# A change to a kernel

A Trainium2 kernel in raw Bass. Each change is traced through the code before it is run; then its result is given, and at the end why.

## The inputs

From the reference program:

~~~python
kernel_name = 'mk_vit_tower_d2_tok_img256_r4_e4b103'
~~~

The reference program's inputs, by name, type and shape:

~~~text
x: float32 [4, 3, 224, 224]
L0_tok_ln1_g: float32 [192]
L0_tok_ln1_b: float32 [192]
L0_tok_W1: float32 [192, 64]
L0_tok_b1: float32 [64]
L0_tok_ln2_g: float32 [64]
L0_tok_ln2_b: float32 [64]
L0_tok_Wp1: float32 [64, 64]
L0_tok_bp1: float32 [64]
L0_tok_lnp_g: float32 [64]
L0_tok_lnp_b: float32 [64]
L0_tok_Wp2: float32 [64, 64]
L0_tok_bp2: float32 [64]
L0_attn_wq: float32 [64, 64]
L0_attn_wk: float32 [64, 64]
L0_attn_wv: float32 [64, 64]
L0_attn_wa: float32 [64, 128]
L0_attn_wg: float32 [64, 64]
L0_attn_wo: float32 [64, 64]
L0_attn_gn_weight: float32 [64]
L0_attn_gn_bias: float32 [64]
L0_attn_bias: float32 [64]
L0_ffn_sW1: float32 [64, 64]
L0_ffn_sb1: float32 [64]
L0_ffn_sW2: float32 [64, 128]
L0_ffn_sb2: float32 [128]
L0_ffn_sW3: float32 [128, 64]
L0_ffn_sb3: float32 [64]
L0_ffn_eW1: float32 [4, 64, 128]
L0_ffn_eb1: float32 [4, 128]
L0_ffn_eW2: float32 [4, 128, 64]
L0_ffn_eb2: float32 [4, 64]
L0_ffn_eW3: float32 [4, 64, 64]
L0_ffn_eb3: float32 [4, 64]
L0_ffn_gW: float32 [64, 4]
L0_ffn_gb: float32 [4]
L1_attn_Q: float32 [8, 32, 64]
L1_attn_K: float32 [8, 32, 64]
L1_attn_VO: float32 [8, 64, 64]
L1_ffn_router_w: float32 [8, 64]
L1_ffn_w1: float32 [8, 64, 64]
L1_ffn_b1: float32 [8, 64]
L1_ffn_w2: float32 [8, 64, 64]
L1_ffn_b2: float32 [8, 64]
~~~

## The kernel

This version passes the check below. Parts that the changes do not touch are left out, as marked.

~~~python
from contextlib import ExitStack
import numpy as np
import concourse.bass as bass
from concourse import mybir
from concourse.alu_op_type import AluOpType as ALU
F32 = mybir.dt.float32
F32R = mybir.dt.float32r
ACT = mybir.ActivationFunctionType
AX = mybir.AxisListType
B, C, IMG, PS = 4, 3, 224, 8
NP = IMG // PS
TOK = NP * NP
HALF = TOK // 2
HCOL = NP // 2
D = 64
FEAT = C * PS * PS
KF = FEAT // 2
REP = 3
EPS = 1e-5
T = 112
NT = TOK // T
REST = HALF % T
OROWS = D + REST
HEADS, R = 8, 32
# ... lines 25 to 29 left out
E0, E1 = 4, 8
PAIRS = E1 // 2
GT = 98
NGT = HALF // GT
NQ = 2 * NGT
HROWS = 98
OJ, OC = 2, HCOL // 2
KT = 128
# ... lines 38 to 41 left out
class Tally:
    def __init__(self, start=0):
        self.n, self.reg = start, 0
    def one(self):
        self.n += 1
        return 1
# ... lines 48 to 52 left out
    before = {t: t.n for t in per}
# ... lines 54 to 72 left out
def columns(table):
    at, out = 0, {}
# ... lines 75 to 78 left out
COLS_A, WIDTH_A = columns(TABLE_A)
EARLY_A = COLS_A["wp1_t"][0]
COLS_B, WIDTH_B = columns(TABLE_B)
def build(nc, x, table_a, table_b, out):
    ctx = ExitStack()
    with ctx:
        def sem(name):
            return ctx.enter_context(nc.semaphore(name))
        def sb(stack, name, shape, dt=F32):
            return stack.enter_context(nc.sbuf_tensor(name, shape, dt))
# ... lines 89 to 96 left out
        masks = sb(ctx, "masks", [KT, 4])
        mx = sb(ctx, "mx", [T, 2, 2, NT])
        mxf = sb(ctx, "mxf", [T, NT])
        mhl = sb(ctx, "mhl", [T, 2 * NT], F32R)
        mT = sb(ctx, "mT", [2 * NT, T], F32R)
# ... lines 102 to 109 stand in the diff
        wp1g = sb(reg1, "wp1g", [128, 128])
        wp2c = sb(reg1, "wp2c", [128, 128])
        woyc = sb(reg1, "woyc", [128, 128])
        b1c = sb(reg1, "b1c", [128, 1])
        biasc = sb(reg1, "biasc", [128, 3])
# ... lines 115 to 124 left out
        h2 = sb(reg1, "h2", [128, E0 // 2, 2, HALF])
        sb(reg1, "high_keys", [128, 1664])
        gate0 = Gate(lambda n, shape, dt=F32: sb(reg1, n, shape, dt), E0)
        s1 = sb(reg1, "s1", [128, HALF])
# ... lines 129 to 135 stand in the diff
        QKL = sb(reg1, "QKL", [128, 2, B * 2, TOK], F32R)
        reg2 = ExitStack()
        wa = sb(reg2, "wa", [128, WIDTH_A])
        XF = sb(reg2, "XF", [D, B, TOK])
        sq = sb(reg2, "sq", [128, B, HALF])
        rs = sb(reg2, "rs", [128, HALF])
        reg2.close()
        reg2 = ExitStack()
# ... lines 144 to 150 stand in the diff
        zi = sb(reg2, "zi", [OROWS, NT])
        part = sb(reg2, "part", [OROWS, 3, NT * D])
        whole = sb(reg2, "OUT", [128, B, NT * D])
        OUT = whole[0:OROWS, :, :]
        Qs = sb(reg2, "Qs", [HROWS, 4, TOK], F32R)
# ... lines 156 to 158 left out
        XL = [whole[0:D, 3, b * KT:(b + 1) * KT] if b < B - 1 else whole[0:D, 1, B * D:B * D + KT] for b in range(B)]
        left_hi = sb(reg2, "left_hi", [KT, B, D], F32R)
        VL = sb(reg2, "VL", [KT, B, 2 * D], F32R)
        reg2.close()
        reg1.close()
# ... lines 164 to 172 stand in the diff
        Y = sb(reg1, "Y", [128, B, HALF])
        OT = sb(reg1, "OT", [OJ * NP, B, 2, OC * D])
        reg1.close()
        P = ctx.enter_context(nc.psum_tensor("P", [128, 8, 512], F32))
        def bank(n, w=HALF):
            return P[:, n, 0:w]
        def A(name, rows=128):
            lo, hi = COLS_A[name]
            return wa[0:rows, lo:hi]
        def Bt(name, rows=128):
            lo, hi = COLS_B[name]
            return wb[0:rows, lo:hi]
        def col(name, n=0, rows=128):
            lo = COLS_A[name][0] + n
# ... lines 187 to 194 left out
        vec_step, act_step = sem("vec_step"), sem("act_step")
        pair_full, pair_done, turned_full, turned_done = sem("pair_full"), sem("pair_done"), sem("turned_full"), sem("turned_done")
# ... lines 197 to 199 left out
        eps_set, woy_ready, sel0_ready, sel1_ready = sem("eps_set"), sem("woy_ready"), sem("sel0_ready"), sem("sel1_ready")
# ... lines 201 to 211 left out
        logits_full, expo_in, expo_out, gates_ready = (sem("logits_full"), sem("expo_in"), sem("expo_out"),
                                                       sem("gates_ready"))
        hid_full, hid_done = sem("hid_full"), sem("hid_done")
        wbc_full, wbc_done, moe_full = sem("wbc_full"), sem("wbc_done"), sem("moe_full")
        qk_full, qk_hi, qk_lo = sem("qk_full"), sem("qk_hi"), sem("qk_lo")
        qk_raw, pool_hi, qk_split = sem("qk_raw"), sem("pool_hi"), sem("qk_split")
# ... lines 218 to 221 left out
        masks_set, left_step, left_ready = sem("masks_set"), sem("left_step"), sem("left_ready")
        z_hi, z_ready, keys_left = sem("z_hi"), sem("z_ready"), sem("keys_left")
# ... lines 224 to 228 left out
        added, summed, join_full = sem("added"), sem("summed"), sem("join_full")
# ... lines 230 to 238 left out
        RAW = [(b, n) for b in range(B) for n in range(4) if b or n >= 2]
# ... lines 240 to 246 left out
        EARLY, LAST = range(B - 1), B - 1
        FIRST_ROUND = MOE1 + 2
        LAST_BANK, ROWS_BANKS = 4, (6, 5, 6, 4)
# ... lines 250 to 279 left out
        WBC_BANKS = (5, 6)
        def hidden_pair(m):
            return 2 * (m % 2) if m < AHEAD else 0
        def gate_pair(m):
            return 0 if m > AHEAD + PAIRS and m % 2 else 2
# ... lines 285 to 292 left out
        def score_bank(j):
            return SCORE_BANK + j % RING
# ... lines 295 to 320 left out
        rows = out.rearrange("b (k i h j cd) d -> b i k h j (cd d)", k=REP, i=NP, h=2, j=OJ)
# ... lines 322 to 327 left out
        def _(sync):
# ... lines 329 to 341 left out
            def fill_stacks(i, s, queries=0, keys=0):
                rows = slice(s * R, (s + 1) * R)
# ... lines 344 to 404 left out
        def _(scalar):
            scalar.dma_start(wa[:, 0:EARLY_A], table_a[:, 0:EARLY_A]).then_inc(wa_in, 16)
            steps = Tally()
# ... lines 408 to 441 left out
            def rstd(dst, variance, small):
                nc.scalar.activation(dst, variance, ACT.Ln, bias=small).then_inc(act_step, steps.one())
                scalar.wait_ge(act_step, steps.now())
                nc.scalar.activation(dst, dst, ACT.Exp, scale=-0.5).then_inc(rstd_ready, 1)
            def norm(S):
                if S != TOK2:
                    nc.scalar.preload_act_table_set(LN_EXP)
                for b in range(B):
# ... lines 450 to 452 left out
                    rows = state[:, b, :] if S == TOK2 else xhat[:, b, :] if S == MOE0 else rows_bank(S, b)
# ... lines 454 to 479 left out
            def hidden(key, dst, func, bias=None, rows=128, width=HALF):
                k = HID[key]
                scalar.wait_ge(hid_full, k + 1)
                nc.scalar.activation(dst, P[0:rows, k % 4, 0:width], func, **({} if bias is None else dict(bias=bias)))\
                  .then_inc(hid_done, 1)
            for b in range(B + 1):
                c = b - 1
                if b >= 1:
# ... lines 488 to 494 left out
                    for h in range(2):
                        hidden(("s2", c, h), s2[:, h, :], ACT.Relu, col("sb2"))
                if b < B:
# ... lines 498 to 504 stand in the diff
                            if (b, e, h) in ((0, 1, 1), (0, 3, 0)):
                                exponents(e // 2)
# ... lines 507 to 516 left out
            def project_raw(b, n):
                q, g = QK_ORDER[n]
                m = RAW.index((b, n))
                for h in range(2):
                    scalar.wait_ge(qk_full, 8 * b + 2 * n + h + 1)
                    nc.scalar.activation(QKL[:, q, 2 * b + g, h * HALF:(h + 1) * HALF].bitcast(F32),
                                         bank(raw_banks(m)[h]), ACT.Copy).then_inc(qk_raw, 1)
            def values_out(b):
# ... lines 525 to 528 left out
                nc.scalar.activation(left[:, b, 0:D - 1], P[0:KT, XV_BANK, NK * D:NK * D + D - 1], ACT.Copy).then_inc(xv_done, 1)
# ... lines 530 to 539 left out
            def max_rows(i, s, place):
                n, at = place
                scalar.wait_ge(turn_full, 4 * i + s + 1)
                nc.scalar.activation(mT[:, :], P[0:2 * NT, n, at:at + T], ACT.Copy).then_inc(turn_done, 1)
            for j in range(LEAD):
                if j == 8:
                    max_rows(0, 0, FIRST_ROWS)
                for kind, *at in BETWEEN.get(j, ()):
                    if kind == "qk":
                        project_raw(*at)
                    else:
                        values_out(*at)
# ... lines 552 to 565 stand in the diff
                if not first:
                    scalar.wait_ge(proj_full, n)
                nc.scalar.activation(CT[:, :], bank(CTX_BANK), ACT.Copy).then_inc(ctx_done, 1)
            def half_distance(k):
                n = slice(0, NROWS) if k == 0 else slice(NROWS, None)
                scalar.wait_ge(expo_in, 4 + k)
                nc.scalar.activation(gate1.e21[:, n], gate1.d21[:, n], ACT.Tanh, scale=-0.5).then_inc(expo_out, 1)
# ... lines 573 to 595 left out
            def gelu(m):
                scalar.wait_ge(pair_full, m + 1)
                n = hidden_pair(m)
                nc.scalar.activation(g1[:, m // PAIRS, m % PAIRS, :, :], P[:, n:n + 2, 0:HALF], ACT.Gelu,
                                     bias=Bt("mb1")[:, m % PAIRS:m % PAIRS + 1]).then_inc(pair_done, 1)
# ... lines 601 to 608 left out
            def rows_out_of(b, part):
                c0, c1 = OUT_PARTS[part]
                scalar.wait_ge(out_full, 2 * b + part + 1)
                nc.scalar.activation(OT[:, b, :, :].rearrange("p h (c d) -> p h c d", d=D)[:, :, c0:c1, :],
                                     P[0:OJ * NP, block_bank(b, part), 0:(c1 - c0) * 128].rearrange("p (c h d) -> p h c d", h=2, d=D),
                                     ACT.Copy).then_inc(out_done, 1)
# ... lines 615 to 618 left out
            for b in range(1, B):
                for part in range(2):
                    rows_out_of(b, part)
                store(scalar, b, 1, BY_ACT[b, 1])
        @block.gpsimd
        def _(pool):
            pool.wait_ge(t0_done, GROUPS)
            nc.gpsimd.memset(gate0.wsp[:, :, :].bitcast(F32), 0.0).then_inc(rows0_cleared, 1)
            for m, (b, n) in enumerate(RAW):
                for q, g in (QK_ORDER[n],):
                    for h in range(2):
                        k = 2 * m + h
                        cols = (slice(None), q, 2 * b + g, slice(h * HALF, (h + 1) * HALF))
                        pool.wait_ge(qk_raw, k + 1)
                        nc.gpsimd.tensor_copy(QKH[cols], QKL[cols].bitcast(F32)).then_inc(pool_hi, 1)
                        pool.wait_ge(pool_hi, k + 1)
                        nc.gpsimd.tensor_tensor(QKL[cols], QKL[cols].bitcast(F32), QKH[cols].bitcast(F32), ALU.subtract)\
                          .then_inc(qk_split, 1)
            def add_head(b, h):
                pool.wait_ge(proj_done, HEADS * b + h + 1)
                if h == 0:
                    nc.gpsimd.tensor_copy(OUT[:, b, :], part[:, 0, :]).then_inc(added, 1)
                else:
                    pool.wait_ge(added, HEADS * b + h)
                    nc.gpsimd.tensor_tensor(OUT[:, b, :], OUT[:, b, :], part[:, h % HG % 3, :], ALU.add).then_inc(added, 1)
            def left_operands():
                pool.wait_ge(xv_done, B)
                pool.wait_ge(masks_set, 1)
                nc.gpsimd.memset(left[:, :, D - 1:D], 1.0).then_inc(left_step, 1)
                pool.wait_ge(left_step, 1)
                nc.gpsimd.tensor_copy(left_hi[:, :, :], left[:, :, :]).then_inc(left_step, 1)
                pool.wait_ge(left_step, 2)
                nc.gpsimd.tensor_tensor(left_lo[:, :, :], left[:, :, :], left_hi[:, :, :].bitcast(F32), ALU.subtract).then_inc(left_step, 1)
# ... lines 652 to 654 left out
                pool.wait_ge(left_step, 5)
                nc.gpsimd.tensor_tensor(left[:, :, :], left[:, :, :], left_lo[:, :, :], ALU.add).then_inc(left_step, 1)
                pool.wait_ge(left_step, 6)
                for h in range(2):
                    nc.gpsimd.tensor_scalar(VL[:, :, h * D:(h + 1) * D], left[:, :, :], masks[:, 2 + h:3 + h], None, ALU.mult)\
                      .then_inc(left_ready, 1)
            def split_left(n):
# ... lines 662 to 671 stand in the diff
                pool.wait_ge(slot_in[s], 96 * (i + 1))
                nc.gpsimd.tensor_copy(Ks[:, s, TOK:TOK + KT].rearrange("p (c k) -> p c k", k=LEFT),
                                      Ks[:, s, NK * KT:TOK].bitcast(F32).unsqueeze(1).broadcast_to([HROWS, COPIES, LEFT])).then_inc(keys_left, 1)
            for n in range(2):
                last_keys(n)
            left_operands()
            split_left(0)
            for n in range(NH - 3):
                last_keys(n + 2)
                split_left(n + 1)
                add_head(n // HEADS, n % HEADS)
            last_keys(NH - 1)
            split_left(NH - 2)
            pool.wait_ge(join_full, 1)
            nc.gpsimd.memset(gate1.wsp[:, :, :].bitcast(F32), 0.0).then_inc(rows_cleared, 1)
            add_head(B - 1, HEADS - 3)
# ... lines 688 to 696 left out
        def _(pe):
            def mm(dst, lhsT, rhs, start=True, stop=True, **more):
                return nc.tensor.matmul(dst, lhsT, rhs, start=start, stop=stop, **more)
# ... lines 700 to 733 left out
            def norm(S, source=None, count=None, meanwhile=None):
# ... lines 735 to 746 left out
                for b in range(B):
                    if S != TOK2:
                        pe.wait_ge(copied, B * (S - POOL3) + b + 1)
                    rows = slice(b * R, (b + 1) * R)
# ... lines 751 to 782 left out
            def token_rows(b):
# ... lines 784 to 787 left out
                mm(main_bank(GATE, b), A("wp2"), act[:, b, :]).then_inc(main_full, 1)
            norm(GATE, meanwhile=token_rows)
            for b in range(B):
                pe.wait_ge(normed, 4 * GATE + b + 1)
                mm(bank(b), A("wg"), act[:, b, :]).then_inc(main_full, 1)
# ... lines 793 to 811 left out
            def bank_of(key, first):
# ... lines 813 to 816 left out
                elif k < size:
                    pe.wait_ge(h_ready, B)
# ... lines 819 to 825 stand in the diff
            ew3 = A("ew3").rearrange("p (e n) -> p e n", e=E0 // 2)
            sw2 = A("sw2").rearrange("p (h n) -> p h n", h=2)
            ew1 = A("ew1").rearrange("p (e n) -> p e n", e=E0)
            def shared_first(b):
                mm(bank(bank_of(("s1", b), 0)), A("sw1"), xhat[:, b, :]).then_inc(hid_full, 1)
            def first_layer(b, amid=None):
                for e in range(E0):
                    if e == ROWS_AT and amid is not None:
                        amid()
                    for h in range(2):
                        n, rows = bank_of(("l1", b, e, h), 0), slice(h * D, (h + 1) * D)
                        mm(bank(n), ew1[rows, e, :], xhat[rows, b, :]).then_inc(hid_full, 1)
# ... lines 838 to 844 left out
            def rows_of(b):
                if b == 0:
                    pe.wait_ge(gates_ready, 1)
                gate_rows(bank_of(("wT", b), 0), gate0.wsp, b, hid_full)
# ... lines 849 to 855 stand in the diff
                for h in range(2):
                    if (b, n) in RAW:
                        m = RAW.index((b, n))
# ... lines 859 to 867 left out
                    rows = slice(h * D, (h + 1) * D)
                    mm(bank(banks[h]), qk[rows, q, g, h, :], xhat[rows, b, :]).then_inc(qk_full, 1)
            def centre(b):
# ... lines 871 to 873 left out
                mm(bank(max(4, 3 + b)), Bt("center"), H[:, b, :]).then_inc(centred, 1)
# ... lines 875 to 881 left out
            def spread_rstd(images, ready):
                pe.wait_ge(rstd_ready, ready)
                for b in images:
                    pe.wait_ge(copied, B * (ATT - POOL3) + b + 1)
                    rows = slice(b * R, (b + 1) * R)
                    mm(bank(max(4, 3 + b)), spread[rows, :], rs[rows, :]).then_inc(rstd_full, 1)
# ... lines 888 to 896 left out
            for b in range(B):
                second_layer(b, 1)
                pe.wait_ge(hid_done, HID["s1", b] + 1)
                for h in range(2):
                    rows = slice(h * D, (h + 1) * D)
                    mm(bank(bank_of(("s2", b, h), 0)), sw2[rows, h, :], s1[rows, :]).then_inc(hid_full, 1)
# ... lines 903 to 908 left out
                    first_layer(b + 1, lambda: rows_amid(b))
                else:
# ... lines 911 to 927 stand in the diff
                for m in range(E0):
                    if m == 2 and b + 1 < B:
                        second_layer(b + 1, 0)
                    pe.wait_ge(wbc_done, E0 * b + m + 1)
# ... lines 932 to 941 left out
            def turn_values(b):
# ... lines 943 to 954 left out
                mm(P[0:KT, XV_BANK, NK * D:(NK + 1) * D],
                   XL[b], Bt("ident", D)[:, 0:D]).then_inc(xv_full, 1)
# ... lines 957 to 963 left out
            def max_turn(i, s, place):
                n, at = place
                pe.wait_ge(mhl_ready, 4 * i + s + 1)
                nc.tensor.transpose(P[0:2 * NT, n, at:at + T], mhl[:, :].bitcast(F32), Bt("ident", T)[:, 0:T]).then_inc(turn_full, 1)
            def score_half(i, s, u, c, first):
# ... lines 969 to 976 left out
                if u == 0 and c == 0:
                    pe.wait_ge(keys_left, 4 * i + s + 1)
                keys = Ks[:, s, (u - 1) * KT:u * KT] if u else Ks[:, s, TOK:TOK + KT]
                mm(P[0:KT, score_bank(j), 0:HALF], keys, Qs[:, s, c * HALF:(c + 1) * HALF]).then_inc(st_full, 1)
# ... lines 981 to 1011 left out
            def join(b, n):
# ... lines 1013 to 1021 left out
                for h in range(2):
                    own = slice(h * D, h * D + REST)
# ... lines 1024 to 1028 left out
            def row_variances(images, n):
                for b in images:
                    pe.wait_ge(squared, B * MOE1 + b + 1)
                    pe.wait_ge(copied, B * (MOE1 - POOL3) + b + 1)
                    at = 0 if b == LAST else b * R
                    last = mm(P[at:at + R, n, 0:HALF], means[:, :], sqm[:, b, :])
                last.then_inc(var_full, 1)
            def spread_rows(images, n):
                pe.wait_ge(rstd_ready, FIRST_ROUND + (LAST in images))
                for b in images:
                    rows = slice(0, R) if b == LAST else slice(b * R, (b + 1) * R)
                    mm(bank(n + b % B if b != LAST else n), spread[rows, :], rsm[rows, :]).then_inc(rstd_full, 1)
            def router(images, n):
                for b in images:
                    pe.wait_ge(normed, 4 * MOE1 + b + 1)
                    at = 0 if b == LAST else b * R
                    last = mm(P[at:at + R, n, 0:HALF], Bt("router"), xhat[:, b, :])
                last.then_inc(logits_full, 1)
            def turn_router(images, n):
                rows = len(images) * R
# ... lines 1049 to 1101 left out
            pe.wait_ge(qk_raw, 2 * len(RAW))
# ... lines 1103 to 1107 left out
            def hidden_layer(m):
# ... lines 1109 to 1114 left out
                if m == B * PAIRS - PAIRS:
                    pe.wait_ge(normed, 4 * MOE1 + B)
                for h in range(2):
                    rows = slice(h * D, (h + 1) * D)
                    last = mm(bank(hidden_pair(m) + h), mw1[rows, m % PAIRS, :], xhat[rows, m // PAIRS, :])
# ... lines 1120 to 1126 stand in the diff
                if m == 0:
                    pe.wait_ge(pair_done, AHEAD)
                elif m == AHEAD + PAIRS + 1:
                    pe.wait_ge(pair_done, B * PAIRS)
                elif m > AHEAD + PAIRS + 1:
                    pe.wait_ge(gate_used, m - 1)
                else:
                    pe.wait_ge(gate_used, m)
# ... lines 1135 to 1141 stand in the diff
                if b or part:
                    pe.wait_ge(out_done, 2 * b + part if (b, part) != (LAST, 1) else 2 * b)
                c0, c1 = OUT_PARTS[part]
                for c in range(c0, c1):
                    w = OJ * NP
                    last = nc.tensor.transpose(P[0:w, block_bank(b, part), (c - c0) * 128:(c - c0 + 1) * 128], Y[:, b, c * w:(c + 1) * w],
                                               Bt("ident"))
                last.then_inc(out_full, 1)
            hidden_layer(0)
            for half in range(2):
                head_out(7, 3, False, half)
# ... lines 1153 to 1159 stand in the diff
            join(LAST, LAST_BANK)
            pe.wait_ge(turned_done, 1)
            rows_of_image(2)
# ... lines 1163 to 1169 left out
            for b in range(B):
                sums = MOE1_BANKS[b % 2]
                if b == 1:
                    pe.wait_ge(turned_done, 3)
# ... lines 1174 to 1180 stand in the diff
                        gate_of(m + 1)
                    if AHEAD + m < B * PAIRS:
                        hidden_layer(AHEAD + m)
# ... lines 1184 to 1189 left out
                    elif m == 10:
                        pe.wait_ge(gates_ready, 3)
# ... lines 1192 to 1206 left out
        def _(vector):
            steps = Tally()
            def own():
                vector.wait_ge(vec_step, steps.now())
            nc.vector.memset(eps[:, :], EPS).then_inc(eps_set, 1)
            nc.vector.memset(VB[:, :, :], 0.0).then_inc(vec_step, steps.one())
            nc.vector.memset(means[:, :], 0.0).then_inc(vec_step, steps.one())
# ... lines 1214 to 1217 left out
            def stats(g, p):
                for q in range(4):
                    nc.vector.bn_stats(bst[:, p, q, :], pixels(g, q)).then_inc(vec_step, steps.one())
# ... lines 1221 to 1224 left out
            def apply(g, p):
                vector.wait_ge(sd_ready, g + 1)
                nc.vector.reciprocal(ri[:, p, :], sd[:, p, :]).then_inc(vec_step, steps.one())
# ... lines 1228 to 1252 left out
            def split_weights(hi, lo, w):
                nc.vector.tensor_copy(hi, w).then_inc(vec_step, steps.one())
                own()
                return nc.vector.tensor_tensor(lo, w, hi.bitcast(F32), ALU.subtract)
# ... lines 1257 to 1281 left out
            def weights():
# ... lines 1283 to 1287 left out
                nc.vector.tensor_copy(biasc[:, :], P[:, 1, 128:131]).then_inc(vec_step, steps.one())
                vector.wait_ge(bias_full, 1)
                nc.vector.tensor_scalar(ycol[:, :], col("gn_w"), 0.0, col("gn_b"), ALU.mult, ALU.add).then_inc(vec_step, steps.one())
# ... lines 1291 to 1294 left out
            def later_operands():
                vector.wait_ge(vo_full, 1)
                for h in range(2):
                    part_ = slice(h * D, (h + 1) * D)
                    at = h * (D + 1)
# ... lines 1300 to 1308 stand in the diff
            for h in range(2):
                last = nc.vector.tensor_copy(spread[h * D:(h + 1) * D, :], Bt("sel1", D)[:, 0:128])
            last.then_inc(means_set, 1)
            nc.vector.tensor_reduce(masks[:, 0:2], Bt("ident").rearrange("p (g k c) -> p k g c", k=2, c=LEFT), AX.XY, ALU.add)
# ... lines 1313 to 1331 left out
            def tt(o, a, b_, op):
                nc.vector.tensor_tensor(o, a, b_, op).then_inc(vec_step, steps.one())
                own()
            def reduce(o, a, op):
                nc.vector.tensor_reduce(o, a, AX.X, op).then_inc(vec_step, steps.one())
                own()
            def copy_logits(gate, n):
                vector.wait_ge(logits_full, n)
                nc.vector.tensor_copy(gate.lt[:, :], bank(4)).then_inc(logits_out, 1)
            def gating():
                N, E = B * NGT * 2, E0
                gate, idx = gate0, A("idx0", GT).unsqueeze(1).broadcast_to([GT, N, E])
# ... lines 1344 to 1349 left out
                nc.vector.tensor_tensor(gate.dif, gate.a[:, :, :], over(gate.m), ALU.subtract).then_inc(expo_in, 1)
                vector.wait_ge(expo_in, 1)
                nc.vector.scalar_tensor_tensor(gate.s1[:, :, :], gate.dif, 0.0, idx, ALU.is_equal, ALU.mult)                  .then_inc(vec_step, steps.one())
# ... lines 1353 to 1355 left out
                nc.vector.scalar_tensor_tensor(gate.p[:, :, :], gate.s1[:, :, :], -1e30, gate.dif, ALU.mult, ALU.add)                  .then_inc(vec_step, steps.one())
                own()
                nc.vector.tensor_reduce(gate.d21, gate.p[:, :, :], AX.X, ALU.max).then_inc(expo_in, 1)
# ... lines 1359 to 1362 left out
                nc.vector.reciprocal(gate.v1[:, :], gate.v1[:, :]).then_inc(vec_step, steps.one())
                own()
                vector.wait_ge(expo_out, 2)
                nc.vector.scalar_tensor_tensor(gate.d21, gate.e21, -1.0, gate.v1[:, :], ALU.add, ALU.mult).then_inc(expo_in, 1)
# ... lines 1367 to 1370 left out
                nc.vector.tensor_scalar(gate.v1[:, :], gate.e21, 0.5, 0.5, ALU.mult, ALU.add).then_inc(vec_step, steps.one())
                nc.vector.tensor_scalar(gate.v2[:, :], gate.e21, -0.5, 0.5, ALU.mult, ALU.add).then_inc(vec_step, steps.one())
                own()
                tt(gate.s1[:, :, :], gate.s1[:, :, :], over(gate.v1), ALU.mult)
                tt(gate.s2[:, :, :], gate.s2[:, :, :], over(gate.v2), ALU.mult)
# ... lines 1376 to 1385 stand in the diff
                vector.wait_ge(wbc_full, n + 1)
                nc.vector.tensor_tensor(buf, bank(WBC_BANKS[n % 2]), buf, ALU.mult).then_inc(wbc_done, 1)
            for b in range(B):
                for e in range(E0):
# ... lines 1390 to 1417 left out
            def minus_max(i, s, turns):
                vector.wait_ge(max_done, 14 * (4 * i + s) + 14)
                nc.vector.tensor_tensor(mxf[:, :], mx[:, s % 2, 0, :], mx[:, s % 2, 1, :], ALU.max).then_inc(vec_step, steps.one())
# ... lines 1421 to 1423 left out
                nc.vector.tensor_scalar(mhl[:, 0:NT], mxf[:, :], -1.0, None, ALU.mult).then_inc(vec_step, steps.one())
                own()
                nc.vector.scalar_tensor_tensor(mhl[:, NT:2 * NT], mxf[:, :], -1.0, mhl[:, 0:NT].bitcast(F32),
                                               ALU.mult, ALU.subtract).then_inc(mhl_ready, 1)
            def divide(i, s, first=False):
                got = P[0:OROWS, OUT_BANK, 0:NT * (D + 1)].rearrange("p (t d) -> p t d", d=D + 1)
                vector.wait_ge(proj_full, 4 * i + s + 1)
                nc.vector.reciprocal(zi[:, :], got[:, :, D]).then_inc(vec_step, steps.one())
                own()
                if s == 3:
                    vector.wait_ge(added, 4 * i + 1)
                elif s == 0 and not first:
                    vector.wait_ge(added, 4 * i)
                nc.vector.tensor_tensor(part[:, s % 3, :].rearrange("p (t d) -> p t d", d=D), got[:, :, 0:D],
                                        zi[:, :].unsqueeze(2).broadcast_to([OROWS, NT, D]), ALU.mult).then_inc(proj_done, 1)
            def four_heads(i, first=False, final=False):
                for s in range(4):
# ... lines 1441 to 1455 left out
                        divide(i if s else i - 1, (s - 1) % 4, first)
                    if final and s == 2:
# ... lines 1458 to 1466 stand in the diff
            def centred_rows(b, n):
                if b in EARLY:
# ... lines 1469 to 1479 left out
            def copy_router(images, n):
                rows = len(images) * R
                vector.wait_ge(logits_full, 2 + (LAST in images))
                nc.vector.tensor_copy(gate1.lt[0:rows, :], P[0:rows, n, 0:HALF]).then_inc(logits_out, 1)
# ... lines 1484 to 1492 left out
            def route(images, bank_, stage):
                k, E = int(LAST in images), E1
                n = slice(NROWS, None) if k else slice(0, NROWS)
                N = len(images) * NGT * 2
# ... lines 1497 to 1501 left out
                if stage == 0:
# ... lines 1503 to 1508 left out
                    nc.vector.scalar_tensor_tensor(s1, p, 0.0, idx, ALU.is_equal, ALU.mult).then_inc(vec_step, steps.one())
# ... lines 1510 to 1512 left out
                if stage == 1:
                    nc.vector.scalar_tensor_tensor(p, s1, -1e30, p, ALU.mult, ALU.add).then_inc(vec_step, steps.one())
# ... lines 1515 to 1521 left out
                if stage == 2:
                    vector.wait_ge(expo_out, 4 + k)
                    nc.vector.tensor_scalar(v1, e21, 0.5, 0.5, ALU.mult, ALU.add).then_inc(vec_step, steps.one())
                    nc.vector.tensor_scalar(v2, e21, -0.5, 0.5, ALU.mult, ALU.add).then_inc(vec_step, steps.one())
                    own()
                    tt(s1, s1, over(v1), ALU.mult)
                    tt(s2, s2, over(v2), ALU.mult)
                    tt(p, s1, s2, ALU.add)
# ... lines 1530 to 1542 stand in the diff
            vector.wait_ge(proj_done, NH)
            vector.wait_ge(added, NH - 1)
            nc.vector.tensor_tensor(OUT[:, B - 1, :], OUT[:, B - 1, :], part[:, 0, :], ALU.add).then_inc(summed, 1)
# ... lines 1546 to 1573 left out
class Gate:
    def __init__(self, tile, E):
        N = B * NGT * 2
        wide = {n: tile(f"gate{E}_{n}", [GT, N, E]) for n in ("a", "dif", "ex", "p", "s1", "s2")}
        flat = {n: tile(f"gate{E}_{n}", [GT, N]) for n in ("m", "v1", "v2", "d21", "e21")}
        self.a, self.p, self.s1, self.s2 = wide["a"], wide["p"], wide["s1"], wide["s2"]
        self.dif, self.ex = wide["dif"][:, :, :], wide["ex"][:, :, :]
# ... lines 1581 to 1587 stand in the diff
    a = {k: np.asarray(v) for k, v in inputs.items()}
    tok = {k[7:]: v for k, v in a.items() if k.startswith("L0_tok_")}
    gate = {k[8:]: v for k, v in a.items() if k.startswith("L0_attn_")}
    moe0 = {k[7:]: v for k, v in a.items() if k.startswith("L0_ffn_")}
    moe1 = {k[7:]: v for k, v in a.items() if k.startswith("L1_ffn_")}
    def table(cols, width, blocks):
        t = np.zeros((128, width), np.float32)
        for name, value in blocks.items():
            lo, hi = cols[name]
# ... lines 1597 to 1625 left out
    def gate_biases(v):
        E = v.shape[0]
# ... lines 1628 to 1642 left out
    table_a = table(COLS_A, WIDTH_A, {"ident": eye,
# ... lines 1644 to 1648 left out
        "sel0": pair_selectors(E0), "gb": np.tile(moe0["gb"], (128, 2)),
# ... lines 1650 to 1657 left out
    table_b = table(COLS_B, WIDTH_B, common | {
        "router": padded(diag(moe1["router_w"].T)), "mw1": stacked(moe1["w1"].transpose(1, 0, 2)),
        "mw2": moe1["w2"].reshape(PAIRS, 128, D).transpose(1, 0, 2), "mb2": gate_biases(moe1["b2"]),
        "sel1": pair_selectors(E1), "idx1": np.tile(np.arange(E1, 0, -1, dtype=np.float32), (128, 1)),
# ... lines 1662 to 1669 left out
~~~

## The check

Each version is built for the chip and then run in the instruction-level simulator with its race detector on. The run must end, and the outputs must be finite and agree with the reference within bounds. A version can fail by a data race, a semaphore race, a deadlock, NaN or inf, wrong values, a read of memory that it has not written, or a refusal by the build. The simulator fills memory that was never written with NaN and refuses most reads of bytes that still belong to an earlier tile. The race detector takes semaphore waits and drains, with what follows from them, as order. Queue order serves between TensorE's matmuls and transposes, except in the row-tile case below; on another engine it does not order a compute instruction's write after an earlier compute instruction's read, whatever the distance. It also counts as data races, when nothing orders them, two engines on one PSUM bank and 32-partition quadrant, reads included; two matmuls from different row tiles of one tiling mode into one bank and quadrant; and two Pool instructions in which different Q7 cores both read or both write the same 16 partitions, the cores being counted from each operand's start partition. A wait on an engine's compute instruction covers its earlier compute instructions. Most reads of SBUF or PSUM bytes last written under another tensor's name are refused, padding included.

## Change 1, to the kernel above

~~~diff
--- before.py
+++ after.py
@@ -102,8 +102,8 @@
         reg1 = ExitStack()
         state = sb(reg1, "state", [128, B, HALF])
         act = sb(reg1, "act", [128, B, HALF])
-        sel0r = sb(reg1, "sel0r", [96, E0 // 2, 2, 128], F32R)
-        eb3r = sb(reg1, "eb3r", [96, 2, 128], F32R)
+        sel0r = sb(reg1, "sel0r", [128, E0 // 2, 128], F32R)
+        eb3r = sb(reg1, "eb3r", [D, 2, 128], F32R)
         woy = sb(reg1, "woy", [128, 128])
         w1c = sb(reg1, "w1c", [KF, 2, D])
         wp1c = sb(reg1, "wp1c", [128, 128])
@@ -129,7 +129,7 @@
         s2 = sb(reg1, "s2", [128, 2, HALF])
         sb(reg1, "low_queries", [128, 2432])
         h1 = sb(reg1, "h1", [128, E0, 2, HALF])
-        wT0 = sb(reg1, "wT0", [96, HALF], F32R)
+        wT0 = sb(reg1, "wT0", [128, HALF], F32R)
         reg1.close()
         reg1 = ExitStack()
         QKH = sb(reg1, "QKH", [128, 2, B * 2, TOK], F32R)
@@ -144,7 +144,7 @@
         XVs = sb(reg2, "XVs", [KT, 4, NK * D])
         VBs = sb(reg2, "VBs", [128, 4, 2 * D + 2])
         PT = sb(reg2, "PT", [KT, NK, TOK])
-        E = sb(reg2, "E", [KT, HALF])
+        E = sb(reg2, "E", [KT, 2, HALF])
         Z = sb(reg2, "Z", [KT, HALF], F32R)
         VLs = sb(reg2, "VLs", [KT, 4, 2 * D], F32R)
         CT = sb(reg2, "CT", [128, HALF])
@@ -164,9 +164,9 @@
         reg1 = ExitStack()
         sqm = sb(reg1, "sqm", [128, B, HALF])
         rsm = sb(reg1, "rsm", [128, HALF])
-        wT1 = sb(reg1, "wT1", [96, B, HALF], F32R)
-        mb2r = sb(reg1, "mb2r", [96, 2, 128], F32R)
-        sel1r = sb(reg1, "sel1r", [96, PAIRS, 2, 128], F32R)
+        wT1 = sb(reg1, "wT1", [128, B, HALF], F32R)
+        mb2r = sb(reg1, "mb2r", [D, 2, 128], F32R)
+        sel1r = sb(reg1, "sel1r", [128, PAIRS, 128], F32R)
         gate1 = Gate(lambda n, shape, dt=F32: sb(reg1, n, shape, dt), E1)
         HX = sb(reg1, "HX", [128, B, HALF])
         g1 = sb(reg1, "g1", [128, B, PAIRS, 2, HALF])
@@ -498,7 +498,7 @@
                     hidden(("s1", b), s1[:, :], ACT.Relu, col("sb1"))
                 for e in range(E0):
                     if e == ROWS_AT and b >= 1:
-                        hidden(("wT", c), wT0[:, :], ACT.Copy, rows=96)
+                        hidden(("wT", c), wT0[:, :], ACT.Copy)
                     if b < B:
                         for h in range(2):
                             hidden(("l1", b, e, h), h1[:, e, h, :], ACT.Relu, col("eb1", e))
@@ -552,14 +552,12 @@
             def exp_half(n, s, u, c):
                 scalar.wait_ge(st_full, HEAD_HALVES * n + 2 * u + c + 1)
                 if u == 0:
-                    own = slice(c * D, (c + 1) * D)
-                    dst = E[own, :]
+                    dst = E[:, c, :]
                     if c == 0 and not (isinstance(n, int) and n == 0):
                         scalar.wait_ge(z_ready, 2 * n)
                 else:
-                    own = slice(0, KT)
                     dst = PT[:, u - 1, c * HALF:(c + 1) * HALF]
-                nc.scalar.activation(dst, P[own, score_bank(2 * u + c), 0:HALF],
+                nc.scalar.activation(dst, P[0:KT, score_bank(2 * u + c), 0:HALF],
                                      ACT.Exp, scale=float(D) ** -0.5).then_inc(exp_done, 1)
             def context_out(n, first):
                 scalar.wait_ge(av_done, 7 * n + 7)
@@ -662,10 +660,13 @@
                 pool.wait_ge(exp_done, HEAD_HALVES * n + 2)
                 if n:
                     pool.wait_ge(av_done, 7 * n)
-                nc.gpsimd.tensor_copy(Z[:, :], E[:, :]).then_inc(z_hi, 1)
-                pool.wait_ge(z_hi, n + 1)
-                for own in (slice(32, 64), slice(96, 128)):
-                    nc.gpsimd.tensor_tensor(Z[own, :], E[own, :], Z[own, :].bitcast(F32), ALU.subtract).then_inc(z_ready, 1)
+                for c in range(2):
+                    own = slice(c * D, (c + 1) * D)
+                    nc.gpsimd.tensor_copy(Z[own, :], E[own, c, :]).then_inc(z_hi, 1)
+                pool.wait_ge(z_hi, 2 * n + 2)
+                for c in range(2):
+                    own = slice(c * D + D // 2, (c + 1) * D)
+                    nc.gpsimd.tensor_tensor(Z[own, :], E[own, c, :], Z[own, :].bitcast(F32), ALU.subtract).then_inc(z_ready, 1)
                 pool.wait_ge(z_ready, 2 * n + 2)
             def last_keys(n):
                 i, s = n // 4, n % 4
@@ -819,7 +820,7 @@
                 return n
             def gate_rows(n, wsp, b, full):
                 for ct in range(NGT):
-                    last = nc.tensor.transpose(P[0:96, n, ct * GT:(ct + 1) * GT], wsp[:, ct * B + b, :].bitcast(F32),
+                    last = nc.tensor.transpose(P[:, n, ct * GT:(ct + 1) * GT], wsp[:, ct * B + b, :].bitcast(F32),
                                                Bt("ident", GT)[:, 0:GT])
                 last.then_inc(full, 1)
             ew2 = A("ew2").rearrange("p (e n) -> p e n", e=E0)
@@ -849,7 +850,8 @@
             def broadcast_gate(sel, rows, n):
                 if n >= 2:
                     pe.wait_ge(wbc_done, n - 1)
-                mm(bank(WBC_BANKS[n % 2]), sel, rows).then_inc(wbc_full, 1)
+                own = slice(n % 2 * D, (n % 2 + 1) * D)
+                mm(bank(WBC_BANKS[n % 2]), sel[own, :], rows[own, :]).then_inc(wbc_full, 1)
             qk = A("qk").rearrange("p (q g h n) -> p q g h n", q=2, g=2, h=2)
             def project_pair(b, n):
                 q, g = QK_ORDER[n]
@@ -911,17 +913,17 @@
                     rows_of(b)
                 pe.wait_ge(hid_done, HID["wT", b] + 1)
                 if b == 0:
-                    pe.wait_ge(sel0_ready, 2)
+                    pe.wait_ge(sel0_ready, 3)
                 for m in range(2):
-                    broadcast_gate(sel0r[:, 0, m, :], wT0[:, :], E0 * b + m)
+                    broadcast_gate(sel0r[:, 0, :], wT0[:, :], E0 * b + m)
                 if b >= 1:
                     pe.wait_ge(h_ready, B + b)
                 for part in range(2):
-                    mm(bank(7), eb3r[:, part, :], wT0[:, :], part == 0, False, skip_group_check=True)
+                    mm(bank(7), eb3r[:, part, :], wT0[0:D, :], part == 0, False, skip_group_check=True)
                 for h in range(2):
                     mm(P[h * D:(h + 1) * D, 7, 0:HALF], A("sw3"), s2[:, h, :], False, False, skip_group_check=True)
                 for m in range(2, E0):
-                    broadcast_gate(sel0r[:, 1, m - 2, :], wT0[:, :], E0 * b + m)
+                    broadcast_gate(sel0r[:, 1, :], wT0[:, :], E0 * b + m)
                 if b == B - 1:
                     for n in range(2):
                         project_pair(0, n)
@@ -1120,7 +1122,7 @@
                 last.then_inc(pair_full, 1)
             def rows_of_image(b):
                 for ct in range(NGT):
-                    last = nc.tensor.transpose(P[0:96, ROWS_BANKS[b], ct * GT:(ct + 1) * GT],
+                    last = nc.tensor.transpose(P[:, ROWS_BANKS[b], ct * GT:(ct + 1) * GT],
                                                gate1.wsp[:, rows_of_gates(ct, b), :].bitcast(F32), Bt("ident", GT)[:, 0:GT])
                 last.then_inc(turned_full, 1)
             def gate_of(m):
@@ -1135,7 +1137,8 @@
                 if m % PAIRS == 0:
                     pe.wait_ge(turned_done, m // PAIRS + 1)
                 for h in range(2):
-                    last = mm(bank(gate_pair(m) + h), sel1r[:, m % PAIRS, h, :], wT1[:, m // PAIRS, :])
+                    own = slice(h * D, (h + 1) * D)
+                    last = mm(bank(gate_pair(m) + h), sel1r[own, m % PAIRS, :], wT1[own, m // PAIRS, :])
                 last.then_inc(gate_full, 1)
             def turn_out(b, part):
                 pe.wait_ge(h_ready, 3 * B + b + 1)
@@ -1153,7 +1156,7 @@
             head_rest(3)
             hidden_layer(1)
             pe.wait_ge(gates_ready, 2)
-            pe.wait_ge(sel1_ready, 2)
+            pe.wait_ge(sel1_ready, 3)
             rows_of_image(0)
             pe.wait_ge(ctx_done, NH)
             rows_of_image(1)
@@ -1174,7 +1177,7 @@
                 if b >= 2:
                     pe.wait_ge(h_ready, 3 * B + b - 1)
                 for part in range(2):
-                    mm(bank(sums), mb2r[:, part, :], wT1[:, b, :], part == 0, False, skip_group_check=True)
+                    mm(bank(sums), mb2r[:, part, :], wT1[0:D, b, :], part == 0, False, skip_group_check=True)
                 for p in range(PAIRS):
                     m = PAIRS * b + p
                     if m + 1 < B * PAIRS:
@@ -1300,9 +1303,10 @@
                     nc.vector.tensor_copy(VB[part_, :, at:at + D], P[part_, 5, 0:HEADS * D].rearrange("p (e d) -> p e d", d=D))
                     last = nc.vector.tensor_copy(VB[part_, :, at + D], wa[part_, COLS_A["e63"][0]:COLS_A["e63"][1]].broadcast_to([D, HEADS]))
                 last.then_inc(vb_ready, 1)
-                nc.vector.tensor_copy(sel0r[:, :, :, :], A("sel0", 96).rearrange("p (e h n) -> p e h n", e=E0 // 2, h=2))\
-                  .then_inc(sel0_ready, 1)
-                split_weights(eb3r[:, 0, :], eb3r[:, 1, :], A("eb3", 96)).then_inc(sel0_ready, 1)
+                for h in range(2):
+                    nc.vector.tensor_copy(sel0r[h * D:(h + 1) * D, :, :],
+                                          A("sel0", D).rearrange("p (e h n) -> p e h n", e=E0 // 2, h=2)[:, :, h, :]).then_inc(sel0_ready, 1)
+                split_weights(eb3r[:, 0, :], eb3r[:, 1, :], A("eb3", D)).then_inc(sel0_ready, 1)
             vector.wait_ge(wb_in, 32)
             own()
             nc.vector.tensor_copy(means[:, 0:2], Bt("mean")[:, 0:128:D]).then_inc(vec_step, steps.one())
@@ -1376,10 +1380,11 @@
                 tt(gate.p[:, :, :], gate.s1[:, :, :], gate.s2[:, :, :], ALU.add)
                 w = gate.p.rearrange("p (n h) e -> p n (h e)", h=2)
                 vector.wait_ge(rows0_cleared, 1)
-                hi, lo = gate.wsp[:, :, 0:2 * E], gate.wsp[:, :, 32:32 + 2 * E]
-                nc.vector.tensor_copy(hi, w).then_inc(vec_step, steps.one())
+                both = [GT, N // 2, 2, 2 * E]
+                hi, lo = (gate.wsp.rearrange("p n (c x) -> p n c x", c=2)[:, :, :, k:k + 2 * E] for k in (0, 32))
+                nc.vector.tensor_copy(hi, w.unsqueeze(2).broadcast_to(both)).then_inc(vec_step, steps.one())
                 own()
-                nc.vector.tensor_tensor(lo, w, hi.bitcast(F32), ALU.subtract).then_inc(gates_ready, 1)
+                nc.vector.tensor_tensor(lo, w.unsqueeze(2).broadcast_to(both), hi.bitcast(F32), ALU.subtract).then_inc(gates_ready, 1)
             copy_logits(gate0, 1)
             gating()
             def times_gate(n, buf):
@@ -1458,9 +1463,10 @@
                         for b in EARLY:
                             centred_rows(b, b)
             def operands():
-                nc.vector.tensor_copy(sel1r[:, :, :, :], Bt("sel1", 96).rearrange("p (e h n) -> p e h n", e=PAIRS, h=2))\
-                  .then_inc(sel1_ready, 1)
-                split_weights(mb2r[:, 0, :], mb2r[:, 1, :], Bt("mb2", 96)).then_inc(sel1_ready, 1)
+                for h in range(2):
+                    nc.vector.tensor_copy(sel1r[h * D:(h + 1) * D, :, :],
+                                          Bt("sel1", D).rearrange("p (e h n) -> p e h n", e=PAIRS, h=2)[:, :, h, :]).then_inc(sel1_ready, 1)
+                split_weights(mb2r[:, 0, :], mb2r[:, 1, :], Bt("mb2", D)).then_inc(sel1_ready, 1)
             def join_rows(b, n):
                 vector.wait_ge(join_full, b + 1)
                 nc.vector.tensor_tensor(H[:, b, :], bank(n), H[:, b, :], ALU.add).then_inc(h_ready, 1)
@@ -1530,13 +1536,14 @@
                     w = p.rearrange("p (n h) e -> p n (h e)", h=2)
                     vector.wait_ge(rows_cleared, 1)
                     at = slice(NGT * len(EARLY), None) if k else slice(0, NGT * len(EARLY))
-                    hi, lo = gate1.wsp[:, at, 0:2 * E], gate1.wsp[:, at, 32:32 + 2 * E]
-                    nc.vector.tensor_copy(hi, w).then_inc(vec_step, steps.one())
+                    both = [GT, N // 2, 2, 2 * E]
+                    hi, lo = (gate1.wsp.rearrange("p n (c x) -> p n c x", c=2)[:, at, :, r:r + 2 * E] for r in (0, 32))
+                    nc.vector.tensor_copy(hi, w.unsqueeze(2).broadcast_to(both)).then_inc(vec_step, steps.one())
                     own()
-                    nc.vector.tensor_tensor(lo, w, hi.bitcast(F32), ALU.subtract).then_inc(gates_ready, 1)
+                    nc.vector.tensor_tensor(lo, w.unsqueeze(2).broadcast_to(both), hi.bitcast(F32), ALU.subtract).then_inc(gates_ready, 1)
             def rows_in(b):
                 vector.wait_ge(turned_full, b + 1)
-                nc.vector.tensor_copy(wT1[:, b, :], P[0:96, ROWS_BANKS[b], 0:HALF]).then_inc(turned_done, 1)
+                nc.vector.tensor_copy(wT1[:, b, :], P[:, ROWS_BANKS[b], 0:HALF]).then_inc(turned_done, 1)
             for stage in range(3):
                 route(EARLY, 1, stage)
             divide(7, 3)
@@ -1581,7 +1588,7 @@
         self.m, self.v1, self.v2 = flat["m"], flat["v1"], flat["v2"]
         self.d21, self.e21 = flat["d21"][:, :], flat["e21"][:, :]
         self.lt = tile(f"gate{E}_lt", [128, HALF])
-        self.wsp = tile(f"gate{E}_wsp", [GT, B * NGT, 96], F32R)
+        self.wsp = tile(f"gate{E}_wsp", [GT, B * NGT, 128], F32R)
 def kernel(**inputs):
     import concourse.bacc as bacc
     from concourse.bass_utils import run_bass_kernel_spmd as run
~~~

### Trace

1. The hunks in order.
- Tiles: `sel0r` becomes [128, 2, 128], `eb3r` [64, 2, 128], `wT0` [128, 392], `E` [128, 2, 392], `wT1` [128, 4, 392], `mb2r` [64, 2, 128], `sel1r` [128, 4, 128].
- `hidden(("wT", c))` copies 128 rows.
- `exp_half`: for u = 0 writes `E[:, c, :]` from all 128 partitions.
- `split_left`: two copies into `Z`, `z_hi` target 2n+2.
- `gate_rows`, `rows_of_image`: transposes write 128 partitions.
- `broadcast_gate`: K = 64 at row tile `n % 2 * D`, bank `WBC_BANKS[n % 2]`.
- MoE0 loop: `sel0_ready` 3, `eb3r` against `wT0[0:D]` into bank 7.
- `gate_of`: K = 64 at row tile h·64. `sel1_ready` 3. `mb2r` against `wT1[0:D]` into `bank(sums)`.
- VectorE: two selector copies each, bias splits on 64 rows, hi/lo written twice into `wsp`, `rows_in` on 128 rows; `wsp` 128 wide.

2. Space and placement, bytes per partition. First region: `sel0r` 2048 to 1024, `gate0.wsp` [98, 16, 96] 6144 to 8192; net +1024. The shift: tiles between `sel0r` and `wsp` sit 1024 lower, and `s1`, `s2`, `low_queries`, `h1`, `wT0` sit 1024 higher. Attention region: `E` 1568 to 3136, so `Z`, `CT`, `part`, `OUT`, `Qs`, `VL` rise 1568. Last region: `sel1r` 4096 to 2048, `wsp` +2048; `gate1` tiles move 2048 lower, `HX`, `g1`, `Y`, `OT` stay. These regions alias, since `reg1.close()` and `reg2.close()` free bytes for reuse. Do the spacers `high_keys` (6656 bytes) and `low_queries` (9728 bytes) still cover the slices of `QKH`/`QKL` that `project_pair(0, n)` leads to while MoE0 tiles are live? One slice is 784·4 = 3136 bytes. The spacers are wider than two and three slices respectively: 6656 − 6272 = 384, 9728 − 9408 = 320. A shift of 1024 exceeds both margins if each spacer must hold that many slices. `high_keys` moves down 1024, `low_queries` up 1024. The tile sizes in lines 89–96 and 115–124 and the writers of those slices are left out, so the addresses cannot be formed.

3. Which slices could those spacers hold? `QKH` starts at the region base, 16 slices of 3136 = 50176 bytes. Slice (q=0, 0..1) is bytes 0–6272, over `state` (6272 bytes), which does not move. Slice (q=1, 0) starts at 25088. `QKL` starts at 50176; its (0,0), (0,1) slices end at 56448, (1,0) starts at 75264. `RAW` excludes b = 0, n < 2: only two projections are written early, one or two slices of each tile. The names suggest keys in `QKH` (25088 to at most 31360) and queries in `QKL` (50176 to at most 56448). Distance between the two starts: 25088. From the start of `high_keys` to the start of `low_queries` before: 6656 + six wide tiles of 32·4·4 = 512 (3072) + five flat of 128 (640) + `lt` 1568 + `wsp` 6144 + `s1` 1568 + `s2` 3136 = 22784. So `low_queries` spans offsets 22784–32512 from the old `high_keys` start. With the keys slice at offset x in the spacer, the query slice starts at x + 25088. After: `high_keys` spans −1024 to 5632, `low_queries` 23808 to 33536. The query slice at x + 25088 ≥ 23808 and ending at most 32512 stays covered. The key slice needs x + width ≤ 5632: impossible for width 6272, possible for 3136 if x ≤ 2496.

4. Is x formable? `state` 6272 + `act` 6272 + `sel0r` 2048 + `eb3r` 1024 + `woy` 512 + `w1c` 512 + `wp1c`, `wp1g`, `wp2c`, `woyc` 2048 + small columns + `h2` 6272 = about 24976, before the omitted lines 115–124. That is about 100 bytes under 25088, but `H` or `xhat` may be declared in the omitted lines, which would void the placement. If the omitted tiles are small, x is at most about 100 and the spacer of 6656 covers 25088–31360, two slices, with under 400 bytes left. After the shift the spacer ends near 30600, and `gate0.a` (512 bytes) and the head of `dif` fall under the tail of slice (1,1). Those gate tiles are used only in `gating()`, on VectorE, and ScalarE `exponents`, long before `project_pair(0, n)` at b = 3. `wbc_done` from VectorE and `gates_ready` order them ahead through TensorE. So an overlap there is ordered. `QK_ORDER` is left out; with n < 2 giving one key slice only, no overlap arises at all.

5. `E` and `Z`. ScalarE writes `E[:, 0]` then `E[:, 1]`; Pool waits `exp_done >= HEAD_HALVES*n + 2`, covering both. Rewrite waits `z_ready >= 2n`, which covers both subtractions and, by engine, the copies. All 128 partitions of the score bank are written by `mm(P[0:KT, score_bank(j)...], keys, ...)`. The new rows hold Exp of real scores with the same max row, finite as their copies are. `z_hi`: n = 0 waits 2, n = 31 waits 64; equals the increments.

6. Pool cores. Copy c=0 reads `E[0:64, 0]`, writes `Z[0:64]`; copy c=1 reads `E[64:128, 1]`, writes `Z[64:128]`; disjoint partitions. Each subtraction follows the `z_hi` wait; 32:64 and 96:128 are disjoint. `pool.wait_ge(z_ready, 2n+2)` orders the next trip.

7. Gate layout. `wsp` as (c=2, x=64): hi at 0 and 64, lo at 32 and 96, width 8 or 16; remaining columns come from the Pool memsets over the whole tile. The patterns have three free dims. After the transpose, rows 64:128 copy rows 0:64. `sel0r[64:128, e]` takes table rows 0:64 with h = 1, a VectorE copy from quadrant 0 to 64, one input; `spread[h*D:...]` has that form. Rows 64–95 formerly multiplied zero gate columns, so dropping them from `eb3r`, `mb2r` loses nothing. `sel0_ready`, `sel1_ready` each get 2 + 1 = 3.

8. Row tiles and banks. `broadcast_gate` even n: row tile 0, bank 5; odd n: row tile 64, bank 6; reuse waits `wbc_done >= n-1`. Bank 7: `eb3r` matmuls are now 64-row mode, tile 0, both parts the same tile. Bank 7's neighbours `sw3` (lhsT `A("sw3")`, 128 rows) and the `ew3` products are full-row, another mode; previous images are ordered by `h_ready`. Did bank 5 or 6 earlier take a 64-row write from the other tile? `project_pair` writes `banks[h]` at row tile h·64; its banks and waits are left out (859–867). `gate_of`: bank `gate_pair+h` at tile h·64; `hidden_layer` uses `hidden_pair+h` with the same h, both pairs even, so each bank keeps one tile. `spread_rows` uses 32-row mode. `bank(sums)` takes tile 0; `MOE1_BANKS` is left out.

9. Widened PSUM accesses. `gate_rows` and `rows_of_image` now touch quadrant 3. The hidden ring banks are read on 128 rows, so `bank_of`'s waits cover whole banks. `ROWS_BANKS` (6, 5, 6, 4): earlier users on quadrant 3 could be unordered; image 1 waits `ctx_done >= NH`, image 2 waits `turned_done >= 1` after the 128-row read. Readers such as `context_out` use all 128 rows, so they already overlapped the old rows.

10. Weighing. No printed line gives a certain fault. The risks: the 1568-byte shift of attention tiles against last-region tiles, and row-tile pairs in banks 5/6 with `project_pair`. The riskiest new access is the 64-row `broadcast_gate`, closed by the parity of `WBC_BANKS[n % 2]` and `pe.wait_ge(wbc_done, n - 1)`. A pass is expected, a data race being the likeliest alternative.

Verdict before the run: it passes the check (chance of passing: 57 in 100).

### Result

The version failed with a data race.

~~~text
RaceCondition: Serialization hazard (Pool instruction with Q7 core 4 reading SBUF partitions 64-79 then Pool instruction with Q7 core 0 reading SBUF partitions 64-79): the earlier instruction is Pool instruction #72 and engine Pool is only synchronized with Pool instructions through #70 when the current instruction issues; two Q7 cores both reading, or both writing, the same 16 SBUF partitions at the same time can corrupt data and hang the Pool engine (seen on trn2 hardware). Make the Pool engine wait for the earlier instruction's completion before it issues the current one.
Earlier instruction:
I-1704 :  PL TensorScalarPtr out=[dt.float32r@VL_set+64:[[512, 128], [128, 4], [1, 64]]] in=[dt.float32@OUT_set+448:[[1792, 128], [1, 256]], dt.float32@masks_set+3:[[4, 128], [1, 1]]] op0=AluOpType.mult reverse0=False op1=AluOpType.bypass reverse1=False apply_transpose=False is_tensor_scalar_addr=False is_scalar_tensor_tensor=False is_tensor_tensor_scan=False negate_second_output=False  update:S[left_ready]++1
Current instruction:
I-1707 :  PL TensorCopy out=[dt.float32r@Z_set+25088:[[392, 64], [1, 392]]] in=[dt.float32@E_set+50568:[[784, 64], [1, 392]]]  update:S[z_hi]++1
~~~

## Trying a fix

The earlier instruction, Pool #72, is `left_operands`' h = 1 product into `VL`: 128 partitions from partition 0, so core 4 reads 64-79. The current one is `split_left(0)`'s c = 1 copy: `E[64:128, 1, :]` starts at 64, so core 0 reads 64-79. Pool is ordered only through #70; the `exp_done` wait does not cover #72, and nobody waits for the first copy. The change set this off by cutting the `Z` copy in two. Step 6 compared the new copies only with each other. Later heads repeat the slip: `last_keys(n + 2)` reads 98 partitions just before `split_left(n + 1)`, and `add_head` uses 120. A repair must complete all earlier Pool work before each offset copy. Waiting for the c = 0 copy does that for every head; waiting on `left_ready` would mend only head 0.

~~~diff
--- before.py
+++ after.py
@@ -664,5 +664,5 @@
                     own = slice(c * D, (c + 1) * D)
                     nc.gpsimd.tensor_copy(Z[own, :], E[own, c, :]).then_inc(z_hi, 1)
-                pool.wait_ge(z_hi, 2 * n + 2)
+                    pool.wait_ge(z_hi, 2 * n + c + 1)
                 for c in range(2):
                     own = slice(c * D + D // 2, (c + 1) * D)
~~~

The first copy starts at partition 0 and keeps the cores' usual partitions. Waiting for `z_hi` at 2n + 1 covers it and every earlier Pool instruction before the copy at 64; 2n + 2 then covers both before the subtractions. Counts and bytes stay unchanged, and Pool waits only on its own issued work, so no deadlock arises. The remaining risk is a later fault in the MoE1 row tiles, widened transposes or moved tiles, which this early stop may have hidden. Chance of passing: 77 in 100.

The patched version passed the check.

The run confirms that one wait on `z_hi` between the two copies closes the hazard in all heads; the patched version was not run on a chip. It cures the fault and keeps the change. "A repair must complete all earlier Pool work" is stricter than the rule: only the earlier instructions in which another core reads, or writes, the same 16 partitions as the offset copy have to be complete. The c = 0 copy is not one of them, since the two copies touch disjoint partitions; waiting for it serves because it covers the Pool instructions before it. "nobody waits for the first copy" is false as worded: the old `z_hi` wait covered it, but only after the second copy. The printed lines show no further place to mend.

## Why change 1 failed

The rule comes from the check: Pool cores are counted from each operand's start partition, and two different cores may not both read, or both write, the same 16 partitions without order.

In the passing kernel the copy `Z[:, :]` started at partition 0, as the printed Pool instructions of its callers do, so each core met its usual partitions. The offset subtractions stood between the `z_hi` and `z_ready` waits, which ordered them against everything else on Pool.

The message reports that the hazard can corrupt data and hang the Pool engine, as seen on trn2.

The trace in hindsight. Step 6 went wrong. It compared the two new copies only with each other ("disjoint partitions") and closed with "`pool.wait_ge(z_ready, 2n+2)` orders the next trip". That wait orders what came before it, not the Pool instructions that the callers issue between it and the next `split_left`. The printed callers issue `last_keys`, `add_head` and one memset there, and `left_operands()` before the first `split_left`, none of which ends with a wait on its own last increment.

Step 10's "No printed line gives a certain fault" is therefore false, and so is its naming of the 64-row `broadcast_gate` as the riskiest new access: that was the copy that starts at partition 64. The distance of 22784 bytes in step 3 recounts correctly. The risks named in steps 4, 8 and 9 (shifted tiles, row tiles in banks 5 and 6, quadrant 3) stand unchanged in the patched version, which passed, so the check finds no fault there.

To carry over. When a change gives a Pool operand another start partition, as by splitting an instruction, list the earlier Pool instructions that no wait covers yet, in the callers too. With the cores counted from each operand's start partition, check whether in any of them a different core reads the same 16 partitions that the new instruction reads, or writes the same 16 that it writes. Do the same for the Pool instructions that follow before a wait covers the new one.
